# A change to a kernel

A Trainium2 kernel in Tile. Each change is traced through the code before it is run; then its result is given, and at the end why.

## The inputs

From the reference program:

~~~python
kernel_name = 'mk_cond_resid_d1_seqx_r4_1c5ae6'
~~~

The reference program's inputs, by name, type and shape:

~~~text
x: float32 [128, 64, 256]
cond_1024: float32 [128, 256]
L0_cond_w_q: float32 [256, 256]
L0_cond_b_q: float32 [256]
L0_cond_w_k: float32 [256, 256]
L0_cond_b_k: float32 [256]
L0_cond_w_v: float32 [256, 256]
L0_cond_b_v: float32 [256]
L0_cond_w_o: float32 [256, 256]
L0_cond_b_o: float32 [256]
L0_cond_w_f1: float32 [256, 1024]
L0_cond_b_f1: float32 [1024]
L0_cond_w_f2: float32 [1024, 256]
L0_cond_b_f2: float32 [256]
L0_cond_w_ada: float32 [256, 1536]
L0_cond_b_ada: float32 [1536]
~~~

## The kernel

This version passes the check below.

~~~python
import math
from contextlib import ExitStack
import concourse.bass as bass
import concourse.tile as tile
from concourse import mybir
from concourse.masks import make_identity
from concourse._compat import with_exitstack
F32 = mybir.dt.float32
I32 = mybir.dt.int32
AF = mybir.ActivationFunctionType
ALU = mybir.AluOpType
AX = mybir.AxisListType
MAXT = 0.9999899864196777
A = math.atanh(MAXT)
EPS = 1e-7
EPS2 = EPS * EPS
LN_EPS = 1e-6
def _beta(a, b):
    return math.exp(math.lgamma(a) + math.lgamma(b) - math.lgamma(a + b))
@with_exitstack
def kernel_body(
    ctx: ExitStack,
    tc: tile.TileContext,
    x: bass.AP,
    cond: bass.AP,
    w_q: bass.AP,
    b_q: bass.AP,
    w_k: bass.AP,
    b_k: bass.AP,
    w_v: bass.AP,
    b_v: bass.AP,
    w_o: bass.AP,
    b_o: bass.AP,
    w_f1: bass.AP,
    b_f1: bass.AP,
    w_f2: bass.AP,
    b_f2: bass.AP,
    w_ada: bass.AP,
    b_ada: bass.AP,
    out: bass.AP,
):
    nc = tc.nc
    P = 128
    B, S, D = x.shape
    H = 16
    HD = D // H
    FF = w_f1.shape[1]
    NJ = FF // P
    NT = B * S // P
    G = min(8, NT)
    NSG = NT // G
    R = _beta(HD / 2, 0.5) / _beta(D / 2, 0.5)
    assert S == 64 and D == 256 and G % 4 == 0 and NT % G == 0
    assert math.sqrt(H) / R < 1.0
    const = ctx.enter_context(tc.tile_pool(name="const", bufs=1))
    xp = ctx.enter_context(tc.tile_pool(name="xp", bufs=4))
    big = ctx.enter_context(tc.tile_pool(name="big", bufs=2))
    wk = ctx.enter_context(tc.tile_pool(name="wk", bufs=2))
    sm = ctx.enter_context(tc.tile_pool(name="sm", bufs=2))
    ps = ctx.enter_context(tc.tile_pool(name="ps", bufs=4, space=bass.MemoryType.PSUM))
    ps_sc = ctx.enter_context(tc.tile_pool(name="ps_sc", bufs=1, space=bass.MemoryType.PSUM))
    def bank(name):
        return ps.tile([P, 512], F32, tag="bank", name=name)
    ident = const.tile([P, P], F32, tag="ident", name="ident")
    make_identity(nc, ident)
    ones = const.tile([P, 1], F32, tag="ones", name="ones")
    nc.vector.memset(ones, 1.0)
    half = const.tile([P, 1], F32, tag="half", name="half")
    nc.vector.memset(half, 0.5)
    mhalf = const.tile([P, 1], F32, tag="mhalf", name="mhalf")
    nc.vector.memset(mhalf, -0.5)
    par = const.tile([P, 2], F32, tag="par", name="par")
    nc.vector.tensor_reduce(
        par, ident.rearrange("p (g e s) -> p e g s", e=2, s=HD), AX.XY, ALU.add
    )
    x_t = x.rearrange("(i a) s d -> (a s) i d", a=2)
    out_t = out.rearrange("(i a) s d -> (a s) i d", a=2)
    def load_x(sg):
        t = xp.tile([P, G, D], F32, tag="x", name=f"x{sg}")
        for h in range(2):
            n = G // 2
            nc.sync.dma_start(
                out=t[:, h * n : (h + 1) * n, :],
                in_=x_t[:, sg * G + h * n : sg * G + (h + 1) * n, :],
            )
        return t
    x_first = load_x(0)
    adaT = const.tile([P, 8, B], F32, tag="adaT", name="adaT")
    gate = const.tile([B, 2, D], F32, tag="gate", name="gate")
    cond_sb = wk.tile([B, D], F32, tag="junk_a", name="cond_sb")
    nc.sync.dma_start(out=cond_sb, in_=cond)
    wada = []
    for c in range(2):
        t = wk.tile([P, 6 * D], F32, tag="u", name=f"wada{c}")
        nc.scalar.dma_start(out=t, in_=w_ada[c * P : (c + 1) * P, :])
        wada.append(t)
    badaT = sm.tile([P, 12], F32, tag="badaT", name="badaT", bufs=1)
    nc.sync.dma_start(out=badaT, in_=b_ada.rearrange("(m p) -> p m", p=P))
    bgate = wk.tile([B, 2, D], F32, tag="w", name="bgate")
    for k, c in enumerate((2, 5)):
        nc.sync.dma_start(
            out=bgate[:, k, :], in_=b_ada[c * D : (c + 1) * D].partition_broadcast(B)
        )
    condT = sm.tile([P, 2, B], F32, tag="condT", name="condT", bufs=1)
    cps = bank("cps")
    for c in range(2):
        nc.tensor.transpose(
            cps[:, c * B : (c + 1) * B], cond_sb[:, c * P : (c + 1) * P], ident[:B, :B]
        )
    nc.vector.tensor_copy(condT.rearrange("p c b -> p (c b)"), cps[:, : 2 * B])
    for m in range(8):
        col = m if m < 4 else m + 2
        aps = bank(f"aps{m}")
        for c in range(2):
            nc.tensor.matmul(
                aps[:, :B],
                lhsT=wada[c][:, col * P : (col + 1) * P],
                rhs=condT[:, c, :],
                start=(c == 0),
                stop=(c == 1),
            )
        one = 1.0 if m % 4 >= 2 else 0.0
        nc.vector.tensor_scalar(
            adaT[:, m, :], aps[:, :B], badaT[:, col : col + 1], one, ALU.add, ALU.add
        )
    gps = bank("gps")
    for k, col in enumerate((2, 5)):
        for c in range(2):
            nc.tensor.matmul(
                gps[:B, k * D : (k + 1) * D],
                lhsT=condT[:, c, :],
                rhs=wada[c][:, col * D : (col + 1) * D],
                start=(c == 0),
                stop=(c == 1),
            )
    nc.vector.tensor_tensor(
        gate.rearrange("b k d -> b (k d)"),
        gps[:B, :],
        bgate.rearrange("b k d -> b (k d)"),
        ALU.add,
    )
    wqkv = const.tile([P, 2, 3 * D], F32, tag="wqkv", name="wqkv")
    bqkv = const.tile([P, 3 * D], F32, tag="bqkv", name="bqkv")
    for k, (w, b) in enumerate(((w_q, b_q), (w_k, b_k), (w_v, b_v))):
        nc.scalar.dma_start(
            out=wqkv[:, :, k * D : (k + 1) * D], in_=w.rearrange("(c p) f -> p c f", p=P)
        )
        nc.sync.dma_start(out=bqkv[:, k * D : (k + 1) * D], in_=b.partition_broadcast(P))
    wo = const.tile([P, 2, D], F32, tag="wo", name="wo")
    nc.scalar.dma_start(out=wo, in_=w_o.rearrange("(c p) f -> p c f", p=P))
    bo = const.tile([P, D], F32, tag="bo", name="bo")
    nc.sync.dma_start(out=bo, in_=b_o.partition_broadcast(P))
    w1 = const.tile([P, 2, FF], F32, tag="w1", name="w1")
    nc.scalar.dma_start(out=w1, in_=w_f1.rearrange("(c p) f -> p c f", p=P))
    b1 = const.tile([P, NJ], F32, tag="b1", name="b1")
    nc.sync.dma_start(out=b1, in_=b_f1.rearrange("(j p) -> p j", p=P))
    w2 = const.tile([P, NJ, D], F32, tag="w2", name="w2")
    nc.scalar.dma_start(out=w2, in_=w_f2.rearrange("(j p) f -> p j f", p=P))
    b2 = const.tile([P, D], F32, tag="b2", name="b2")
    nc.sync.dma_start(out=b2, in_=b_f2.partition_broadcast(P))
    def small(tag, shape=None, bufs=None, dtype=F32):
        return sm.tile(shape or [P, G], dtype, tag=tag, name=tag, bufs=bufs)
    def power(o, i, e):
        nc.gpsimd.tensor_tensor(o, i, e.to_broadcast(list(i.shape)), ALU.pow)
    def rsqrt(o, ss, tag):
        shape = list(ss.shape)
        ih = small(tag + "i", shape, dtype=I32)
        nc.vector.tensor_scalar(ih, ss.bitcast(I32), 1, None, ALU.logical_shift_right)
        nc.vector.tensor_scalar(o.bitcast(I32), ih, -1.0, float(0x5F3759DF), ALU.mult, ALU.add)
        hx = small(tag + "h", shape)
        nc.vector.tensor_scalar(hx, ss, -0.5, None, ALU.mult)
        t = small(tag + "t", shape)
        for _ in range(3):
            nc.vector.tensor_tensor(t, o, o, ALU.mult)
            nc.vector.tensor_tensor(t, t, hx, ALU.mult)
            nc.vector.scalar_tensor_tensor(o, t, 1.5, o, ALU.add, ALU.mult)
    def clip_factor(o, ss, tag):
        t = small(tag, list(o.shape))
        nc.vector.tensor_scalar(t, ss, EPS2, None, ALU.max)
        power(t, t, mhalf)
        nc.vector.tensor_scalar(o, t, A, 1.0, ALU.mult, ALU.min)
    def atanh16(n):
        for k in range(4):
            a = small("at_a")
            nc.vector.tensor_scalar(a, n, -1.0, 1.0, ALU.mult, ALU.add)
            nc.vector.scalar_tensor_tensor(a, n, 1.0, a, ALU.add, ALU.mult)
            c = small("at_c")
            power(c, a, half)
            nc.vector.tensor_scalar(c, c, 1.0, None, ALU.add)
            d = small("at_d")
            nc.vector.reciprocal(d, c)
            m = small(f"at_n{k}")
            nc.vector.tensor_tensor(m, n, d, ALU.mult)
            n = m
        n2 = small("at_n2")
        nc.vector.tensor_tensor(n2, n, n, ALU.mult)
        t = small("at_t")
        nc.vector.tensor_scalar(t, n2, 1.0 / 15, None, ALU.mult)
        for k in range(6, 0, -1):
            nc.vector.scalar_tensor_tensor(t, t, 1.0 / (2 * k + 1), n2, ALU.add, ALU.mult)
        o = small("at_o")
        nc.vector.scalar_tensor_tensor(o, t, 1.0, n, ALU.add, ALU.mult)
        return o
    def norm_scalars(src, tag):
        mv = small(tag + "mv", [P, G, 2])
        for i in range(G):
            st = small("bnst", [P, 6], bufs=4)
            nc.vector.bn_stats(st, src[:, i, :])
            nc.vector.bn_aggr(mv[:, i, :], st)
        mean, var = mv[:, :, 0], mv[:, :, 1]
        vv = small(tag + "vv")
        nc.vector.tensor_tensor(vv, mean, mean, ALU.mult)
        nc.vector.tensor_tensor(vv, vv, var, ALU.add)
        nc.vector.tensor_scalar(vv, vv, float(D), None, ALU.mult)
        ss = small("ns_ss")
        nc.vector.tensor_scalar(ss, vv, EPS2, None, ALU.max)
        n = small("ns_n")
        power(n, ss, half)
        rn = small("ns_rn")
        power(rn, ss, mhalf)
        nc.vector.tensor_scalar(n, n, MAXT, None, ALU.min)
        at = atanh16(n)
        c = small("ns_c")
        nc.vector.scalar_tensor_tensor(c, at, 16.0, rn, ALU.mult, ALU.mult)
        q = small("ns_q")
        nc.vector.tensor_tensor(q, c, c, ALU.mult)
        nc.vector.tensor_tensor(q, q, var, ALU.mult)
        nc.vector.tensor_scalar(q, q, LN_EPS, None, ALU.add)
        power(q, q, mhalf)
        s = small(tag + "s")
        nc.vector.tensor_tensor(s, c, q, ALU.mult)
        o = small(tag + "o")
        nc.vector.scalar_tensor_tensor(o, mean, -1.0, s, ALU.mult, ALU.mult)
        return s, o, vv
    def mobius_scalars(x2, w2s, p2, xpd, tag):
        fw = small("mo_fw")
        clip_factor(fw, w2s, "mo_cf")
        m2 = small("mo_m2")
        nc.vector.tensor_tensor(m2, fw, fw, ALU.mult)
        nc.vector.tensor_tensor(m2, m2, p2, ALU.mult)
        nc.vector.tensor_scalar(m2, m2, EPS2, None, ALU.max)
        n = small("mo_n")
        power(n, m2, half)
        rn = small("mo_rn")
        power(rn, m2, mhalf)
        th = small("mo_th")
        nc.scalar.activation(th, n, AF.Tanh)
        k = small("mo_k")
        nc.vector.tensor_tensor(k, th, rn, ALU.mult)
        nc.vector.tensor_tensor(k, k, fw, ALU.mult)
        y2 = small("mo_y2")
        nc.vector.tensor_tensor(y2, k, k, ALU.mult)
        nc.vector.tensor_tensor(y2, y2, p2, ALU.mult)
        xy = small("mo_xy")
        nc.vector.tensor_tensor(xy, k, xpd, ALU.mult)
        t1 = small("mo_t1")
        nc.vector.scalar_tensor_tensor(t1, xy, 2.0, y2, ALU.mult, ALU.add)
        den = small("mo_den")
        nc.vector.tensor_tensor(den, x2, y2, ALU.mult)
        nc.vector.scalar_tensor_tensor(den, xy, 2.0, den, ALU.mult, ALU.add)
        nc.vector.tensor_scalar(den, den, 1.0, EPS, ALU.add, ALU.max)
        rd = small("mo_rd")
        nc.vector.reciprocal(rd, den)
        a = small(tag + "a")
        nc.vector.scalar_tensor_tensor(a, t1, 1.0, rd, ALU.add, ALU.mult)
        b = small(tag + "b")
        nc.vector.tensor_scalar(b, x2, -1.0, 1.0, ALU.mult, ALU.add)
        nc.vector.tensor_tensor(b, b, k, ALU.mult)
        nc.vector.tensor_tensor(b, b, rd, ALU.mult)
        return a, b
    def modulated(src, i, s, o, bi, m, tag, nss):
        xn = wk.tile([P, 2, D], F32, tag="xn", name=f"xn{tag}")
        for t in range(2):
            nc.gpsimd.tensor_scalar(
                xn[:, t, :], src[:, i + t, :], s[:, i + t : i + t + 1], o[:, i + t : i + t + 1],
                ALU.mult, ALU.add,
            )
        tp = bank(f"tp{tag}")
        for c in range(2):
            for t in range(2):
                nc.tensor.transpose(
                    tp[:, c * 256 + t * P : c * 256 + (t + 1) * P],
                    xn[:, t, c * P : (c + 1) * P],
                    ident,
                )
        y = wk.tile([P, 2, 256], F32, tag=f"y{m}", name=f"y{tag}", bufs=1 + m // 4)
        y4 = y.rearrange("p c (b s) -> p c b s", s=S)
        sc = adaT[:, m + 2 : m + 4, bi : bi + 4].unsqueeze(3).to_broadcast([P, 2, 4, S])
        sh = adaT[:, m : m + 2, bi : bi + 4].unsqueeze(3).to_broadcast([P, 2, 4, S])
        nc.vector.tensor_tensor(
            y4, tp.rearrange("p (c b s) -> p c b s", c=2, s=S), sc, ALU.mult
        )
        nc.gpsimd.tensor_tensor(y4, y4, sh, ALU.add)
        ysq = wk.tile([P, 2, 256], F32, tag="sq", name=f"ysq{tag}")
        nc.scalar.activation(ysq, y, AF.Square)
        np_ = bank(f"np{tag}")
        for t in range(2):
            for c in range(2):
                nc.tensor.matmul(
                    np_[:, t : t + 1],
                    lhsT=ysq[:, c, t * P : (t + 1) * P],
                    rhs=ones,
                    start=(c == 0),
                    stop=(c == 1),
                )
        nc.vector.tensor_copy(nss, np_[:, :2])
        return y
    def gated(w, i, k, p, x_row, w2c, p2c, xpc, tag):
        gp = bank(f"g{tag}")
        for t in range(2):
            sel = wk.tile([B, 2, S], F32, tag="sel", name=f"sel{tag}{t}")
            b0 = 2 * (i + t)
            nc.gpsimd.tensor_copy(
                sel, ident[:B, b0 : b0 + 2].unsqueeze(2).to_broadcast([B, 2, S])
            )
            nc.tensor.matmul(
                gp[:, t * D : (t + 1) * D],
                lhsT=sel.rearrange("b a s -> b (a s)"),
                rhs=gate[:, k, :],
                start=True,
                stop=True,
            )
        nc.vector.tensor_tensor(p, w, gp.rearrange("p (t d) -> p t d", t=2), ALU.mult)
        for t in range(2):
            j1 = wk.tile([P, D], F32, tag="junk_a", name=f"j1{tag}{t}")
            nc.scalar.activation(j1, w[:, t, :], AF.Square, accum_out=w2c[:, t : t + 1])
            j2 = wk.tile([P, D], F32, tag="junk_a", name=f"j2{tag}{t}")
            nc.scalar.activation(j2, p[:, t, :], AF.Square, accum_out=p2c[:, t : t + 1])
            j3 = wk.tile([P, D], F32, tag="junk_v", name=f"j3{tag}{t}")
            nc.vector.scalar_tensor_tensor(
                j3, x_row[:, t, :], 1.0, p[:, t, :], ALU.mult, ALU.mult,
                accum_out=xpc[:, t : t + 1],
            )
    def attention_start(sg, xs):
        s, o, x2 = norm_scalars(xs, "n1")
        pg = big.tile([P, G, D], F32, tag="x1", name=f"x1_{sg}")
        return xs, s, o, x2, pg, small("w2c"), small("p2c"), small("xpc")
    def attention_pair(sg, pr, state):
        xs, s, o, x2, pg, w2c, p2c, xpc = state
        if True:
            i = 2 * pr
            gi = sg * G + i
            tag = f"a{gi}"
            nss = small("nss1", [P, 2])
            yT = modulated(xs, i, s, o, 2 * gi, 0, tag, nss)
            fy = small("fy1", [P, 2])
            clip_factor(fy, nss, "cf1")
            yield
            u = wk.tile([P, 2, 3 * D], F32, tag="u", name=f"u{tag}")
            vps = bank(f"v{tag}")
            for t in range(2):
                qk = bank(f"qk{tag}{t}")
                for c in range(2):
                    nc.tensor.matmul(
                        qk,
                        lhsT=yT[:, c, t * P : (t + 1) * P],
                        rhs=wqkv[:, c, 0:512],
                        start=(c == 0),
                        stop=(c == 1),
                    )
                for c in range(2):
                    nc.tensor.matmul(
                        vps[:, t * D : (t + 1) * D],
                        lhsT=yT[:, c, t * P : (t + 1) * P],
                        rhs=wqkv[:, c, 512:768],
                        start=(c == 0),
                        stop=(c == 1),
                    )
                nc.vector.scalar_tensor_tensor(
                    u[:, t, 0:512], qk, fy[:, t : t + 1], bqkv[:, 0:512], ALU.mult, ALU.add
                )
            for t in range(2):
                nc.vector.scalar_tensor_tensor(
                    u[:, t, 512:768], vps[:, t * D : (t + 1) * D], fy[:, t : t + 1],
                    bqkv[:, 512:768], ALU.mult, ALU.add,
                )
            yield
            usq = wk.tile([P, 6, H, HD], F32, tag="usq", name=f"usq{tag}", bufs=1)
            nc.scalar.activation(
                usq.rearrange("p a h e -> p (a h e)"), u.rearrange("p t f -> p (t f)"), AF.Square
            )
            hs = small("hs", [P, 6, H])
            nc.vector.tensor_reduce(hs, usq, AX.X, ALU.add)
            us = small("us", [P, 6])
            nc.vector.tensor_reduce(us, hs, AX.X, ALU.add)
            nc.vector.tensor_scalar(us, us, EPS2, None, ALU.max)
            nc.vector.tensor_scalar(hs, hs, EPS2, None, ALU.max)
            power(us, us, mhalf)
            rh = small("rh", [P, 6, H])
            rsqrt(rh, hs, "rh")
            nc.vector.tensor_scalar(us, us, R * A, R, ALU.mult, ALU.min)
            g = small("g", [P, 6, H])
            nc.vector.scalar_tensor_tensor(
                g, rh, A, us.unsqueeze(2).to_broadcast([P, 6, H]), ALU.mult, ALU.min
            )
            ve = wk.tile([P, 2, H, HD + 1], F32, tag="ve", name=f"ve{tag}")
            nc.gpsimd.memset(ve[:, :, :, HD : HD + 1], R)
            for t in range(2):
                uq = u[:, t, 0:512].rearrange("p (a e) -> p a e", e=HD)
                gq = g[:, 3 * t : 3 * t + 2, :].rearrange("p a h -> p (a h)")
                nc.gpsimd.tensor_tensor(
                    uq, uq, gq.unsqueeze(2).to_broadcast([P, 2 * H, HD]), ALU.mult
                )
                nc.vector.tensor_tensor(
                    ve[:, t, :, 0:HD],
                    u[:, t, 512:768].rearrange("p (h e) -> p h e", e=HD),
                    g[:, 3 * t + 2, :].unsqueeze(2).to_broadcast([P, H, HD]),
                    ALU.mult,
                )
            yield
            kT = wk.tile([P, 2, 2, P], F32, tag="kT", name=f"kT{tag}")
            qx = wk.tile([P, 2, 2, 2, P], F32, tag="qx", name=f"qx{tag}", bufs=1)
            for t in range(2):
                tq = bank(f"tq{tag}{t}")
                for c in range(4):
                    nc.tensor.transpose(
                        tq[:, c * P : (c + 1) * P], u[:, t, c * P : (c + 1) * P], ident
                    )
                tq4 = tq.rearrange("p (a f s) -> p a f s", a=2, f=2)
                for e in range(2):
                    nc.scalar.activation(
                        qx[:, t, :, e, :], tq4[:, 0], AF.Copy, scale=par[:, e : e + 1]
                    )
                nc.vector.tensor_copy(kT[:, t], tq4[:, 1])
            yield
            sc = ps_sc.tile([P, 4, 2, 2, 2, S], F32, tag="sc", name=f"sc{tag}")
            for t in range(2):
                for hf in range(2):
                    for b in range(2):
                        for rg in range(4):
                            rows = slice(32 * rg, 32 * rg + 32)
                            toks = slice(S * b, S * b + S)
                            nc.tensor.matmul(
                                sc[toks, rg, t, hf],
                                lhsT=kT[rows, t, hf, toks],
                                rhs=qx[rows, t, hf, :, toks],
                                start=True,
                                stop=True,
                            )
            pt = wk.tile([P, 4, 2, 2, 2, S], F32, tag="pt", name=f"pt{tag}", bufs=1)
            nc.scalar.activation(
                pt.rearrange("p r t f e s -> p (r t f e s)"),
                sc.rearrange("p r t f e s -> p (r t f e s)"),
                AF.Exp,
                scale=1.0 / math.sqrt(HD),
            )
            yield
            z = wk.tile([P, 2, H, HD], F32, tag="z", name=f"z{tag}", bufs=1)
            for t in range(2):
                av = bank(f"av{tag}{t}")
                avh = av[:, : H * (HD + 1)].rearrange("p (h e) -> p h e", e=HD + 1)
                for h in range(H):
                    hf, rg, e = h // 8, (h % 8) // 2, h % 2
                    for b in range(2):
                        toks = slice(S * b, S * b + S)
                        nc.tensor.matmul(
                            avh[toks, h, :],
                            lhsT=pt[toks, rg, t, hf, e, :],
                            rhs=ve[toks, t, h, :],
                            start=True,
                            stop=True,
                        )
                rd = small("rd", [P, H, 1])
                nc.vector.reciprocal(rd, avh[:, :, HD : HD + 1])
                nc.vector.tensor_tensor(
                    z[:, t], avh[:, :, 0:HD], rd.to_broadcast([P, H, HD]), ALU.mult
                )
            yield
            tz = bank(f"tz{tag}")
            zf = z.rearrange("p t h e -> p t (h e)")
            for c in range(2):
                for t in range(2):
                    nc.tensor.transpose(
                        tz[:, c * 256 + t * P : c * 256 + (t + 1) * P],
                        zf[:, t, c * P : (c + 1) * P],
                        ident,
                    )
            zT = wk.tile([P, 2, 256], F32, tag="zT", name=f"zT{tag}")
            nc.scalar.copy(zT.rearrange("p c s -> p (c s)"), tz)
            yield
            wps = bank(f"w{tag}")
            for t in range(2):
                for c in range(2):
                    nc.tensor.matmul(
                        wps[:, t * D : (t + 1) * D],
                        lhsT=zT[:, c, t * P : (t + 1) * P],
                        rhs=wo[:, c, :],
                        start=(c == 0),
                        stop=(c == 1),
                    )
            w = wk.tile([P, 2, D], F32, tag="w", name=f"w{tag}")
            nc.vector.tensor_tensor(
                w, wps.rearrange("p (t d) -> p t d", t=2),
                bo.unsqueeze(1).to_broadcast([P, 2, D]), ALU.add,
            )
            gated(
                w, gi, 0, pg[:, i : i + 2, :], xs[:, i : i + 2, :],
                w2c[:, i : i + 2], p2c[:, i : i + 2], xpc[:, i : i + 2], tag,
            )
    def attention_finish(sg, state):
        xs, s, o, x2, pg, w2c, p2c, xpc = state
        a, b = mobius_scalars(x2, w2c, p2c, xpc, "m1")
        for i in range(G):
            ax = wk.tile([P, D], F32, tag="ax", name=f"ax{sg}_{i}")
            nc.gpsimd.tensor_scalar(ax, xs[:, i, :], a[:, i : i + 1], 1.0, ALU.mult, ALU.mult)
            nc.vector.scalar_tensor_tensor(
                pg[:, i, :], pg[:, i, :], b[:, i : i + 1], ax, ALU.mult, ALU.add
            )
        return pg
    def mlp_start(sg, xs, x1):
        s, o, x2 = norm_scalars(x1, "n2")
        pg = big.tile([P, G, D], F32, tag="p2", name=f"p2_{sg}", bufs=1)
        return xs, x1, s, o, x2, pg, small("w2d"), small("p2d"), small("xpd")
    def mlp_quad(sg, qd, state):
        xs, x1, s, o, x2, pg, w2c, p2c, xpc = state
        if True:
            i0 = 4 * qd
            tag = f"m{sg * G + i0}"
            nss = small("nss2", [P, 4])
            ys = [
                modulated(
                    x1, i0 + 2 * k, s, o, 2 * (sg * G + i0 + 2 * k), 4, f"{tag}{k}",
                    nss[:, 2 * k : 2 * k + 2],
                )
                for k in range(2)
            ]
            fy = small("fy2", [P, 4])
            clip_factor(fy, nss, "cf2")
            yield
            fb = bank(f"fb{tag}")
            for t in range(4):
                nc.tensor.matmul(
                    fb[:, t * P : (t + 1) * P],
                    lhsT=fy[:, t : t + 1].to_broadcast([P, P]),
                    rhs=ident,
                    start=True,
                    stop=True,
                )
            yT = wk.tile([P, 2, 512], F32, tag="yT", name=f"yT{tag}")
            for k in range(2):
                nc.vector.tensor_tensor(
                    yT[:, :, k * 256 : (k + 1) * 256],
                    ys[k],
                    fb[:, k * 256 : (k + 1) * 256].unsqueeze(1).to_broadcast([P, 2, 256]),
                    ALU.mult,
                )
            yield
            hT = []
            hacc = wk.tile([P, 512], F32, tag="hacc", name=f"hacc{tag}")
            for j in range(NJ):
                hp = bank(f"hp{tag}{j}")
                for c in range(2):
                    nc.tensor.matmul(
                        hp,
                        lhsT=w1[:, c, j * P : (j + 1) * P],
                        rhs=yT[:, c, :],
                        start=(c == 0),
                        stop=(c == 1),
                    )
                hj = wk.tile([P, 512], F32, tag="hT", name=f"hT{tag}{j}", bufs=NJ + 2)
                nc.scalar.activation(hj, hp, AF.Identity, bias=b1[:, j : j + 1])
                hT.append(hj)
                if j % 2:
                    yield
                if j == 0:
                    nc.gpsimd.tensor_tensor(hacc, hj, hj, ALU.mult)
                else:
                    hq = wk.tile([P, 512], F32, tag="hq", name=f"hq{tag}{j}")
                    nc.scalar.activation(hq, hj, AF.Square)
                    nc.gpsimd.tensor_tensor(hacc, hacc, hq, ALU.add)
            hn = bank(f"hn{tag}")
            for t in range(4):
                nc.tensor.matmul(
                    hn[:, t : t + 1],
                    lhsT=hacc[:, t * P : (t + 1) * P],
                    rhs=ones,
                    start=True,
                    stop=True,
                )
            fh = small("fh", [P, 4])
            clip_factor(fh, hn[:, 0:4], "cf3")
            for k in range(2):
                yield
                i = i0 + 2 * k
                fp = bank(f"f{tag}{k}")
                for t in range(2):
                    tt = 2 * k + t
                    for j in range(NJ):
                        nc.tensor.matmul(
                            fp[:, t * D : (t + 1) * D],
                            lhsT=hT[j][:, tt * P : (tt + 1) * P],
                            rhs=w2[:, j, :],
                            start=(j == 0),
                            stop=(j == NJ - 1),
                        )
                f = wk.tile([P, 2, D], F32, tag="w", name=f"ff{tag}{k}")
                for t in range(2):
                    tt = 2 * k + t
                    nc.vector.scalar_tensor_tensor(
                        f[:, t, :], fp[:, t * D : (t + 1) * D], fh[:, tt : tt + 1], b2,
                        ALU.mult, ALU.add,
                    )
                gated(
                    f, sg * G + i, 1, pg[:, i : i + 2, :], x1[:, i : i + 2, :],
                    w2c[:, i : i + 2], p2c[:, i : i + 2], xpc[:, i : i + 2], f"{tag}{k}",
                )
    def mlp_finish(sg, state):
        xs, x1, s, o, x2, pg, w2c, p2c, xpc = state
        a, b = mobius_scalars(x2, w2c, p2c, xpc, "m2")
        for i in range(G):
            ax = wk.tile([P, D], F32, tag="ax", name=f"bx{sg}_{i}")
            nc.vector.scalar_tensor_tensor(
                ax, x1[:, i, :], a[:, i : i + 1], xs[:, i, :], ALU.mult, ALU.add
            )
            nc.vector.scalar_tensor_tensor(
                pg[:, i, :], pg[:, i, :], b[:, i : i + 1], ax, ALU.mult, ALU.add
            )
            if i % 4 == 3:
                g0 = sg * G + i - 3
                nc.sync.dma_start(out=out_t[:, g0 : g0 + 4, :], in_=pg[:, i - 3 : i + 1, :])
    SKEW = 4
    state, mstate = {}, {}
    xt = {0: x_first}
    def attention_all(ready):
        active = []
        npr = NSG * (G // 2)
        n = tick = 0
        while n < npr or active:
            if n < npr and tick % SKEW == 0:
                sg, pr = divmod(n, G // 2)
                if pr == 0:
                    if sg + 1 < NSG:
                        xt[sg + 1] = load_x(sg + 1)
                    state[sg] = attention_start(sg, xt[sg])
                active.append((sg, pr, attention_pair(sg, pr, state[sg])))
                n += 1
            for entry in list(active):
                sg, pr, gen = entry
                if next(gen, "end") == "end":
                    active.remove(entry)
                    if pr == G // 2 - 1:
                        attention_finish(sg, state[sg])
                        ready.append(sg)
                yield
            tick += 1
    def mlp_all(sg):
        st = mlp_start(sg, xt[sg], state[sg][4])
        yield
        for qd in range(G // 4):
            yield from mlp_quad(sg, qd, st)
            yield
        mlp_finish(sg, st)
    ready = []
    att = attention_all(ready)
    mlps = None
    done = 0
    while True:
        a = next(att, "end")
        if mlps is None and ready:
            mlps = mlp_all(ready.pop(0))
        if mlps is not None and next(mlps, "end") == "end":
            mlps = None
        if a == "end" and mlps is None and not ready:
            break
_INS = ["x", "cond_1024"] + [
    "L0_cond_" + n
    for n in (
        "w_q b_q w_k b_k w_v b_v w_o b_o w_f1 b_f1 w_f2 b_f2 w_ada b_ada".split()
    )
]
def kernel(**inputs):
    import numpy as _np
    import concourse.bacc as _bacc
    import concourse.tile as _tile
    from concourse import mybir as _mybir
    from concourse.bass_utils import run_bass_kernel_spmd as _run
    nc = _bacc.Bacc("TRN2", target_bir_lowering=False, num_devices=1)
    arrays, args = {}, []
    for name in _INS:
        a = _np.ascontiguousarray(inputs[name])
        arrays[f"in_{name}_dram"] = a
        args.append(
            nc.dram_tensor(
                f"in_{name}_dram", a.shape, _mybir.dt.from_np(a.dtype), kind="ExternalInput"
            ).ap()
        )
    shape = tuple(inputs["x"].shape)
    args.append(nc.dram_tensor("out_0_dram", shape, _mybir.dt.float32, kind="ExternalOutput").ap())
    with _tile.TileContext(nc) as tc:
        kernel_body(tc, *args)
    r = _run(nc, [arrays], core_ids=[0])
    return r.results[0]["out_0_dram"]
~~~

## The check

Each version is built for the chip and then run in the instruction-level simulator with its race detector on. The run must end, and the outputs must be finite and agree with the reference within bounds. A version can fail by a data race, a semaphore race, a deadlock, NaN or inf, wrong values, a read of memory that it has not written, or a refusal by the build. The simulator fills memory that was never written with NaN and refuses most reads of bytes that still belong to an earlier tile. Tile gives a tile its slot at its first write; tiles of one tag take their slots in the order in which the code first writes them, while other ready work may be reordered; a deadlock over slots is found when the kernel is built.

## Change 1, to the kernel above

~~~diff
--- before.py
+++ after.py
@@ -65,10 +65,6 @@
     make_identity(nc, ident)
     ones = const.tile([P, 1], F32, tag="ones", name="ones")
     nc.vector.memset(ones, 1.0)
-    half = const.tile([P, 1], F32, tag="half", name="half")
-    nc.vector.memset(half, 0.5)
-    mhalf = const.tile([P, 1], F32, tag="mhalf", name="mhalf")
-    nc.vector.memset(mhalf, -0.5)
     par = const.tile([P, 2], F32, tag="par", name="par")
     nc.vector.tensor_reduce(
         par, ident.rearrange("p (g e s) -> p e g s", e=2, s=HD), AX.XY, ALU.add
@@ -160,16 +156,14 @@
     nc.sync.dma_start(out=b2, in_=b_f2.partition_broadcast(P))
     def small(tag, shape=None, bufs=None, dtype=F32):
         return sm.tile(shape or [P, G], dtype, tag=tag, name=tag, bufs=bufs)
-    def power(o, i, e):
-        nc.gpsimd.tensor_tensor(o, i, e.to_broadcast(list(i.shape)), ALU.pow)
     def rsqrt(o, ss, tag):
         shape = list(ss.shape)
-        ih = small(tag + "i", shape, dtype=I32)
+        ih = small(tag + "i", shape, bufs=1, dtype=I32)
         nc.vector.tensor_scalar(ih, ss.bitcast(I32), 1, None, ALU.logical_shift_right)
         nc.vector.tensor_scalar(o.bitcast(I32), ih, -1.0, float(0x5F3759DF), ALU.mult, ALU.add)
-        hx = small(tag + "h", shape)
+        hx = small(tag + "h", shape, bufs=1)
         nc.vector.tensor_scalar(hx, ss, -0.5, None, ALU.mult)
-        t = small(tag + "t", shape)
+        t = small(tag + "t", shape, bufs=1)
         for _ in range(3):
             nc.vector.tensor_tensor(t, o, o, ALU.mult)
             nc.vector.tensor_tensor(t, t, hx, ALU.mult)
@@ -177,89 +171,103 @@
     def clip_factor(o, ss, tag):
         t = small(tag, list(o.shape))
         nc.vector.tensor_scalar(t, ss, EPS2, None, ALU.max)
-        power(t, t, mhalf)
-        nc.vector.tensor_scalar(o, t, A, 1.0, ALU.mult, ALU.min)
-    def atanh16(n):
+        r = small(tag + "r", list(o.shape))
+        rsqrt(r, t, tag)
+        nc.vector.tensor_scalar(o, r, A, 1.0, ALU.mult, ALU.min)
+    def atanh16(n, tag):
         for k in range(4):
-            a = small("at_a")
+            yield
+            a = small(tag + "at_a", bufs=1)
             nc.vector.tensor_scalar(a, n, -1.0, 1.0, ALU.mult, ALU.add)
             nc.vector.scalar_tensor_tensor(a, n, 1.0, a, ALU.add, ALU.mult)
-            c = small("at_c")
-            power(c, a, half)
+            c = small(tag + "at_c", bufs=1)
+            rsqrt(c, a, tag + "at_r")
+            yield
+            nc.vector.tensor_tensor(c, c, a, ALU.mult)
             nc.vector.tensor_scalar(c, c, 1.0, None, ALU.add)
-            d = small("at_d")
+            d = small(tag + "at_d", bufs=1)
             nc.vector.reciprocal(d, c)
-            m = small(f"at_n{k}")
+            m = small(f"{tag}at_n{k}", bufs=1)
             nc.vector.tensor_tensor(m, n, d, ALU.mult)
             n = m
-        n2 = small("at_n2")
+        yield
+        n2 = small(tag + "at_n2", bufs=1)
         nc.vector.tensor_tensor(n2, n, n, ALU.mult)
-        t = small("at_t")
+        t = small(tag + "at_t", bufs=1)
         nc.vector.tensor_scalar(t, n2, 1.0 / 15, None, ALU.mult)
         for k in range(6, 0, -1):
             nc.vector.scalar_tensor_tensor(t, t, 1.0 / (2 * k + 1), n2, ALU.add, ALU.mult)
-        o = small("at_o")
+        o = small(tag + "at_o", bufs=1)
         nc.vector.scalar_tensor_tensor(o, t, 1.0, n, ALU.add, ALU.mult)
         return o
     def norm_scalars(src, tag):
         mv = small(tag + "mv", [P, G, 2])
         for i in range(G):
-            st = small("bnst", [P, 6], bufs=4)
+            st = small(tag + "st", [P, 6], bufs=4)
             nc.vector.bn_stats(st, src[:, i, :])
             nc.vector.bn_aggr(mv[:, i, :], st)
+            if i % 2:
+                yield
         mean, var = mv[:, :, 0], mv[:, :, 1]
         vv = small(tag + "vv")
         nc.vector.tensor_tensor(vv, mean, mean, ALU.mult)
         nc.vector.tensor_tensor(vv, vv, var, ALU.add)
         nc.vector.tensor_scalar(vv, vv, float(D), None, ALU.mult)
-        ss = small("ns_ss")
+        ss = small(tag + "ns_ss", bufs=1)
         nc.vector.tensor_scalar(ss, vv, EPS2, None, ALU.max)
-        n = small("ns_n")
-        power(n, ss, half)
-        rn = small("ns_rn")
-        power(rn, ss, mhalf)
+        rn = small(tag + "ns_rn", bufs=1)
+        rsqrt(rn, ss, tag + "ns_r")
+        yield
+        n = small(tag + "ns_n", bufs=1)
+        nc.vector.tensor_tensor(n, ss, rn, ALU.mult)
         nc.vector.tensor_scalar(n, n, MAXT, None, ALU.min)
-        at = atanh16(n)
-        c = small("ns_c")
+        at = yield from atanh16(n, tag)
+        c = small(tag + "ns_c", bufs=1)
         nc.vector.scalar_tensor_tensor(c, at, 16.0, rn, ALU.mult, ALU.mult)
-        q = small("ns_q")
+        q = small(tag + "ns_q", bufs=1)
         nc.vector.tensor_tensor(q, c, c, ALU.mult)
         nc.vector.tensor_tensor(q, q, var, ALU.mult)
         nc.vector.tensor_scalar(q, q, LN_EPS, None, ALU.add)
-        power(q, q, mhalf)
+        rq = small(tag + "ns_rq", bufs=1)
+        rsqrt(rq, q, tag + "ns_r")
+        yield
         s = small(tag + "s")
-        nc.vector.tensor_tensor(s, c, q, ALU.mult)
+        nc.vector.tensor_tensor(s, c, rq, ALU.mult)
         o = small(tag + "o")
         nc.vector.scalar_tensor_tensor(o, mean, -1.0, s, ALU.mult, ALU.mult)
         return s, o, vv
     def mobius_scalars(x2, w2s, p2, xpd, tag):
-        fw = small("mo_fw")
+        yield
+        fw = small("mo_fw", bufs=1)
         clip_factor(fw, w2s, "mo_cf")
-        m2 = small("mo_m2")
+        yield
+        m2 = small("mo_m2", bufs=1)
         nc.vector.tensor_tensor(m2, fw, fw, ALU.mult)
         nc.vector.tensor_tensor(m2, m2, p2, ALU.mult)
         nc.vector.tensor_scalar(m2, m2, EPS2, None, ALU.max)
-        n = small("mo_n")
-        power(n, m2, half)
-        rn = small("mo_rn")
-        power(rn, m2, mhalf)
-        th = small("mo_th")
+        rn = small("mo_rn", bufs=1)
+        rsqrt(rn, m2, "mo_r")
+        n = small("mo_n", bufs=1)
+        nc.vector.tensor_tensor(n, m2, rn, ALU.mult)
+        th = small("mo_th", bufs=1)
         nc.scalar.activation(th, n, AF.Tanh)
-        k = small("mo_k")
+        yield
+        k = small("mo_k", bufs=1)
         nc.vector.tensor_tensor(k, th, rn, ALU.mult)
         nc.vector.tensor_tensor(k, k, fw, ALU.mult)
-        y2 = small("mo_y2")
+        y2 = small("mo_y2", bufs=1)
         nc.vector.tensor_tensor(y2, k, k, ALU.mult)
         nc.vector.tensor_tensor(y2, y2, p2, ALU.mult)
-        xy = small("mo_xy")
+        yield
+        xy = small("mo_xy", bufs=1)
         nc.vector.tensor_tensor(xy, k, xpd, ALU.mult)
-        t1 = small("mo_t1")
+        t1 = small("mo_t1", bufs=1)
         nc.vector.scalar_tensor_tensor(t1, xy, 2.0, y2, ALU.mult, ALU.add)
-        den = small("mo_den")
+        den = small("mo_den", bufs=1)
         nc.vector.tensor_tensor(den, x2, y2, ALU.mult)
         nc.vector.scalar_tensor_tensor(den, xy, 2.0, den, ALU.mult, ALU.add)
         nc.vector.tensor_scalar(den, den, 1.0, EPS, ALU.add, ALU.max)
-        rd = small("mo_rd")
+        rd = small("mo_rd", bufs=1)
         nc.vector.reciprocal(rd, den)
         a = small(tag + "a")
         nc.vector.scalar_tensor_tensor(a, t1, 1.0, rd, ALU.add, ALU.mult)
@@ -332,7 +340,7 @@
                 accum_out=xpc[:, t : t + 1],
             )
     def attention_start(sg, xs):
-        s, o, x2 = norm_scalars(xs, "n1")
+        s, o, x2 = yield from norm_scalars(xs, "n1")
         pg = big.tile([P, G, D], F32, tag="x1", name=f"x1_{sg}")
         return xs, s, o, x2, pg, small("w2c"), small("p2c"), small("xpc")
     def attention_pair(sg, pr, state):
@@ -379,16 +387,17 @@
             nc.scalar.activation(
                 usq.rearrange("p a h e -> p (a h e)"), u.rearrange("p t f -> p (t f)"), AF.Square
             )
-            hs = small("hs", [P, 6, H])
+            hs = small("hs", [P, 6, H], bufs=1)
             nc.vector.tensor_reduce(hs, usq, AX.X, ALU.add)
             us = small("us", [P, 6])
             nc.vector.tensor_reduce(us, hs, AX.X, ALU.add)
             nc.vector.tensor_scalar(us, us, EPS2, None, ALU.max)
             nc.vector.tensor_scalar(hs, hs, EPS2, None, ALU.max)
-            power(us, us, mhalf)
-            rh = small("rh", [P, 6, H])
+            ru = small("ru", [P, 6])
+            rsqrt(ru, us, "ru")
+            rh = small("rh", [P, 6, H], bufs=1)
             rsqrt(rh, hs, "rh")
-            nc.vector.tensor_scalar(us, us, R * A, R, ALU.mult, ALU.min)
+            nc.vector.tensor_scalar(us, ru, R * A, R, ALU.mult, ALU.min)
             g = small("g", [P, 6, H])
             nc.vector.scalar_tensor_tensor(
                 g, rh, A, us.unsqueeze(2).to_broadcast([P, 6, H]), ALU.mult, ALU.min
@@ -499,16 +508,18 @@
             )
     def attention_finish(sg, state):
         xs, s, o, x2, pg, w2c, p2c, xpc = state
-        a, b = mobius_scalars(x2, w2c, p2c, xpc, "m1")
+        a, b = yield from mobius_scalars(x2, w2c, p2c, xpc, "m1")
         for i in range(G):
             ax = wk.tile([P, D], F32, tag="ax", name=f"ax{sg}_{i}")
+            if i % 2 == 0:
+                yield
             nc.gpsimd.tensor_scalar(ax, xs[:, i, :], a[:, i : i + 1], 1.0, ALU.mult, ALU.mult)
             nc.vector.scalar_tensor_tensor(
                 pg[:, i, :], pg[:, i, :], b[:, i : i + 1], ax, ALU.mult, ALU.add
             )
         return pg
     def mlp_start(sg, xs, x1):
-        s, o, x2 = norm_scalars(x1, "n2")
+        s, o, x2 = yield from norm_scalars(x1, "n2")
         pg = big.tile([P, G, D], F32, tag="p2", name=f"p2_{sg}", bufs=1)
         return xs, x1, s, o, x2, pg, small("w2d"), small("p2d"), small("xpd")
     def mlp_quad(sg, qd, state):
@@ -606,9 +617,11 @@
                 )
     def mlp_finish(sg, state):
         xs, x1, s, o, x2, pg, w2c, p2c, xpc = state
-        a, b = mobius_scalars(x2, w2c, p2c, xpc, "m2")
+        a, b = yield from mobius_scalars(x2, w2c, p2c, xpc, "m2")
         for i in range(G):
             ax = wk.tile([P, D], F32, tag="ax", name=f"bx{sg}_{i}")
+            if i % 2 == 0:
+                yield
             nc.vector.scalar_tensor_tensor(
                 ax, x1[:, i, :], a[:, i : i + 1], xs[:, i, :], ALU.mult, ALU.add
             )
@@ -621,47 +634,48 @@
     SKEW = 4
     state, mstate = {}, {}
     xt = {0: x_first}
-    def attention_all(ready):
-        active = []
-        npr = NSG * (G // 2)
+    def start(sg):
+        if sg + 1 < NSG:
+            xt[sg + 1] = load_x(sg + 1)
+        state[sg] = yield from attention_start(sg, xt[sg])
+    def finish_and_mlp(sg):
+        yield from attention_finish(sg, state[sg])
+        st = yield from mlp_start(sg, xt[sg], state[sg][4])
+        for qd in range(G // 4):
+            yield
+            yield from mlp_quad(sg, qd, st)
+        yield from mlp_finish(sg, st)
+    def attention_all(behind):
+        active, prep = [], start(0)
         n = tick = 0
-        while n < npr or active:
-            if n < npr and tick % SKEW == 0:
+        while n < NSG * (G // 2) or active:
+            if n < NSG * (G // 2) and tick % SKEW == 0:
                 sg, pr = divmod(n, G // 2)
                 if pr == 0:
+                    for _ in prep:
+                        pass
+                    prep = None
                     if sg + 1 < NSG:
-                        xt[sg + 1] = load_x(sg + 1)
-                    state[sg] = attention_start(sg, xt[sg])
+                        prep = start(sg + 1)
                 active.append((sg, pr, attention_pair(sg, pr, state[sg])))
                 n += 1
             for entry in list(active):
                 sg, pr, gen = entry
-                if next(gen, "end") == "end":
+                if not step(gen):
                     active.remove(entry)
                     if pr == G // 2 - 1:
-                        attention_finish(sg, state[sg])
-                        ready.append(sg)
+                        behind.append(finish_and_mlp(sg))
                 yield
+            if prep is not None:
+                step(prep)
             tick += 1
-    def mlp_all(sg):
-        st = mlp_start(sg, xt[sg], state[sg][4])
-        yield
-        for qd in range(G // 4):
-            yield from mlp_quad(sg, qd, st)
-            yield
-        mlp_finish(sg, st)
-    ready = []
-    att = attention_all(ready)
-    mlps = None
-    done = 0
-    while True:
-        a = next(att, "end")
-        if mlps is None and ready:
-            mlps = mlp_all(ready.pop(0))
-        if mlps is not None and next(mlps, "end") == "end":
-            mlps = None
-        if a == "end" and mlps is None and not ready:
-            break
+    def step(gen):
+        return next(gen, "end") != "end"
+    behind = []
+    att = attention_all(behind)
+    while step(att) or behind:
+        if behind and not step(behind[0]):
+            behind.pop(0)
 _INS = ["x", "cond_1024"] + [
     "L0_cond_" + n
     for n in (
~~~

### Trace

1. The hunks, in order.
 - `half` and `mhalf` go from `const`.
 - `power` goes. `rsqrt` scratch (`ih`, `hx`, `t`) becomes `bufs=1`.
 - `clip_factor` gets a tile `tag+"r"` and calls `rsqrt`.
 - `atanh16`, `norm_scalars` and `mobius_scalars` become generators. n1 and n2 scratch tags are separated; `mo_*` become `bufs=1`.
 - `attention_start`, `mlp_start`, `attention_finish` and `mlp_finish` use `yield from`, with yields in the ax loops.
 - `hs` and `rh` become `bufs=1`; `ru` is added.
 - The driver is rewritten: `start`, `finish_and_mlp`, the queue `behind`, and `step`. Tags touched by order include `x1`, `w`, `junk_a`, `bank`, `n1vv`, `x`.

2. Are any readers of the removed names left? `power` was called in `clip_factor`, `atanh16`, `norm_scalars`, `mobius_scalars` and on `us`; every call is replaced, and `half`/`mhalf` had no other reader. Closed.

3. Is the arithmetic kept? `rsqrt(c, a, ...)` then `c*a` gives sqrt(a). With n at most `MAXT`, a is about 2e-5 or more, so it is positive. `rn` comes from ss of at least EPS2 and `n = ss*rn`; `q` has `LN_EPS` added; `us` and `m2` are clamped at EPS2. At ss = 1e-14, o*o is about 1e14, far inside fp32. `rsqrt` writes `o` through `o.bitcast(I32)` before it reads `o`. All operands are VectorE in SBUF; `cf3` reads PSUM only in its first `max`. Values hold.

4. Do new tags collide? `cf1` gives `cf1`, `cf1r`, `cf1i`, `cf1h`, `cf1t`. `mo_r` gives `mo_ri`, `mo_rh`, `mo_rt`, distinct from `mo_rn` and `mo_rd`. `n1at_rt` is distinct from `n1at_t`; `n1st` from `n1s`. No clash among these. Growth is small: the 384-byte tiles fall from 12 slots to 7, which outweighs roughly 35 new 32-byte slots.

5. Can a `bufs=1` tile be wanted while its holder waits? `at_c` of k=1 waits for the `reciprocal` of k=0, already earlier in the chain. `mo_*` is shared by m1 and m2, but only `behind[0]` is stepped, so the uses are sequential. Closed.

6. Generator plumbing: `step` is defined before `att` is first advanced. `for _ in prep` drains `start(sg)`, so `state[sg]` exists before `attention_pair`. An exhausted `prep` stepped again just returns "end". The loop `while step(att) or behind` runs on until the queue is empty. Closed.

7. How far does the MLP now trail the attention in code order? One pair takes 8 nexts (7 yields and the end). With `SKEW = 4` two pairs are active, so `att` yields twice per tick; one group of 4 pairs (G = 8) spans 16 ticks, or 32 yields. Each yield gives one step to `behind[0]`.
 - `finish_and_mlp`, taking NJ = 8: m1 4, ax loop 4, norm 4+1+9+1 = 15, two quads of 1+8 = 18, m2 4, ax loop 4. That is 49 yields, 50 steps, or 25 ticks.
 - With NJ = 4 it is 45 yields, still above 32.
 The former `mlp_all` took about 20 steps and `attention_finish` ran inline, so the old order kept up. The new one falls behind by about 9 ticks per group.

8. Timeline. Group s starts at tick 16s and its last pair ends at tick 16s+19, so behind(0) runs about 19.5 to 44. behind(1) is appended at 35 but runs 44 to 69. Pair 0 of group s reaches `gated` at tick 16s+7: group 2 at 39, group 3 at 55.

9. Which slot does that `gated` need? `pg = big.tile([P, G, D], F32, tag="x1", ...)` has `bufs=2`, first written by `nc.vector.tensor_tensor(p, w, gp...)`. `x1` of group s needs the slot of group s-2, which is last read in `mlp_finish(s-2)` by `ax, x1[:, i, :], a[...]`. For s = 2 this release comes near tick 44, after the write at 39. For s = 3 the release comes near tick 69, after the write at 55.

10. Is a late release alone fatal? No; other ready work may run ahead, so the question is whether `mlp_finish(s-2)` needs anything behind the blocked write. Take s = 3. At tick 55 pair 0 allocates `w` and `gp`, then blocks on `x1`. Its `j2 = ... tag="junk_a"` squares `p`, so it cannot be written. `gated` in the MLP of group 1 also writes `junk_a`, and in code its first call comes near tick 60 (step about 32 of behind(1)). Tiles of one tag are first written in code order, so these `junk_a` tiles stand behind the blocked `j2`. They carry `w2c` and `p2c` through `accum_out`, which `mobius_scalars(..., "m2")` needs before `mlp_finish(1)` can produce `a` and release `x1`. The circle is closed.

11. A second link: pair 1 of group 3 writes another `w` at tick 59. Both `w` slots (`bufs=2`) are then held by writes waiting for `x1`, and `f = wk.tile(... tag="w" ...)` of the MLP of group 1 gets none. For s = 2 the same `junk_a` link appears narrowly: group 0's second quad calls `gated` at steps 41 and 42, ticks 40 to 40.5, after 39.

12. Does the shape reach three or more groups? `NSG = NT // G` depends on B, which is 128 by the input list: NT = 64 and NSG = 8. With NSG at most 2 the `x1` tag never reuses a slot and no circle exists. `xp` with `bufs=4` of 8 KiB each suits a kernel of at least four groups.

13. Another early access: `n1vv` of group 3 waits for `mobius_scalars(..., "m1")` of group 1, which comes late, but only n1 tags stand behind it until then. Loads of `x` go one group earlier over four slots; both are orders that Tile's tracking covers.

14. Weighing: arithmetic, names and space close. The slot circle over `x1` with `junk_a` and `w` is certain once there are four groups, and the build would find it before any run. The forecast is a deadlock.

Verdict before the run: it deadlocks (chance of passing: 27 in 100).

### Result

The version deadlocked.

~~~text
DeadlockException: Deadlock detected!
Tile x4_3179 (needed by I-3180, InstDMACopy from kernel.py::78) is waiting for a slot of tag 'x' of pool 'xp' (bufs=4); all of that tag's slots are held by x0_85, x1_164, x2_399, x3_1547.
Tile n1vv_3691 (needed by I-3692, InstTensorTensor from kernel.py::213) is waiting for a slot of tag 'n1vv' (without tag= or offset=, a tile's tag is its name) of pool 'sm' (bufs=2); all of that tag's slots are held by n1vv_1890, n1vv_585.
Tile x1_2_3072 (needed by I-3970, InstTensorTensor from kernel.py::331) is waiting for a slot of tag 'x1' of pool 'big' (bufs=2); all of that tag's slots are held by x1_0_355, x1_1_1468.
Tile ffm41_4058 (needed by I-4059, InstTensorScalarPtr from kernel.py::610) is waiting for a slot of tag 'w' of pool 'wk' (bufs=2); all of that tag's slots are held by ffm40_4000, wa16_3961.
Tile sela200_4854 (needed by I-4855, InstTensorCopy from kernel.py::321) is waiting for a slot of tag 'sel' of pool 'wk' (bufs=2); all of that tag's slots are held by sela180_4439, sela181_4442.
Tile vea24_5193 (needed by I-5194, InstMemset from kernel.py::406) is waiting for a slot of tag 've' of pool 'wk' (bufs=2); all of that tag's slots are held by vea20_4399, vea22_4800.
Tile ga18_4438 (needed by I-4441, InstMatmult from kernel.py::324) is waiting for a slot of tag 'bank' of pool 'ps' (bufs=4); all of that tag's slots are held by fm41_4041, ga16_3963, gm41_4061, wa18_4431.
If the tiles on a line above must be live at the same time, raise bufs= for their tag or give some of them another tag.
  line 703, in kernel: with _tile.TileContext(nc) as tc:
~~~

## Trying a fix

Steps 9 to 11 found it, one group early: `x1_2` waits on `x1_0`, whose release needs `ffm41`; a `w` slot for that stays with `wa16`, behind `x1_2`. The repair must restore order: two MLP steps per attention yield, since extra `x1` slots would only defer the growing lag.

~~~diff
--- before.py
+++ after.py
@@ -675,6 +675,7 @@
     att = attention_all(behind)
     while step(att) or behind:
-        if behind and not step(behind[0]):
-            behind.pop(0)
+        for _ in range(2):
+            if behind and not step(behind[0]):
+                behind.pop(0)
 _INS = ["x", "cond_1024"] + [
     "L0_cond_" + n
~~~

Four steps per tick finish the 50 steps (with NJ = 8) in 13 ticks: behind(s-2), appended at tick 16(s-1)+3, ends by 16(s-1)+15, before `x1` of group s is written at 16s+7. It also precedes the reuse of `x`; the `n1vv` read in m1 now comes before its slot's next write. No tile or byte is added. The doubt left is a numeric or race fault in the `rsqrt` rewrite that the deadlock hid. Chance of passing: 88 in 100.

The patched version passed the check.

The run confirms that two steps per yield remove the deadlock and that the doubted `rsqrt` rewrite passes; the patched version was not run on a chip. It cures the fault by changing code order: the 50 steps of a chain (with NJ = 8) now take 25 of the 32 yields of a group. The order rests on a count: draining `behind` where `pr == 0`, before a group's first pair, would put the last read of the reused `x1` slot before its next write whatever the count.

## Why change 1 failed

The rule is Tile's, given with the check: tiles of one tag take slots in code order of first write. A program stays free of such circles when each reused slot's last use, read or write, is coded before the next tile's first write. The passing kernel kept that order because `attention_finish` ran inline and `mlp_all` needed about 20 steps against 32 yields per group.

On a chip. The build stops while the instructions are being ordered, so no program exists and nothing reaches a chip.

The trace in hindsight. Steps 7 to 11 decided it, with `x1` and `w`. The weight lay on the wrong group: step 14's "certain once there are four groups" asks for one too many, since the message stops at `x1_2`. Step 11's "ticks 40 to 40.5" is false. The chain's first step falls in tick 19, two per tick, so steps 41 and 42 fall in tick 39, right after the `gated` of group 2's first pair; the ids 3961, 4000 and 4058 agree. Step 11's second link, two attention `w` tiles, is not what was met: one holder is the MLP's `ffm40`. Its `junk_a` link likely keeps `ffm40` in its slot, but the message prints no such line. Step 12's count of groups agrees: `x4` shows at least five groups. NJ = 8 follows from the input list (`L0_cond_w_f1` is [256, 1024]); with 4 those steps would precede tick 39.

To carry over. When a change slows a trailing generator against a leading one, count steps per group on both sides, and see whether the leader's first write to a reused tag is coded before the follower's last read that frees it, with shared tags queued between.
